# A change to a kernel

A Trainium2 kernel in Tile. Each change is traced through the code before it is run; then its result is given, and at the end why.

## The inputs

The reference program's inputs, by name, type and shape:

~~~text
x: float32 [8, 256, 512]
pos_BxS: int32 [8, 256]
cond_2048: float32 [8, 512]
mask_1x1xSxS_ff0: float32 [1, 1, 256, 256]
L0_cond_ln1_w: float32 [512]
L0_cond_ln1_tw: float32 [512, 512]
L0_cond_ln2_w: float32 [512]
L0_cond_ln2_tw: float32 [512, 512]
L0_cond_Wq: float32 [512, 512]
L0_cond_Wk: float32 [64, 512]
L0_cond_Wv: float32 [64, 512]
L0_cond_Wo: float32 [512, 512]
L0_cond_Wg: float32 [2048, 512]
L0_cond_Wu: float32 [2048, 512]
L0_cond_Wd: float32 [512, 2048]
L1_cond_Wqkv: float32 [1536, 512]
L1_cond_q_bias: float32 [512]
L1_cond_v_bias: float32 [512]
L1_cond_scale_mul_log: float32 [1, 16, 1, 1]
L1_cond_Wproj: float32 [512, 512]
L1_cond_bproj: float32 [512]
L1_cond_Wada: float32 [3072, 512]
L1_cond_bada: float32 [3072]
L1_cond_Wfc1: float32 [2048, 512]
L1_cond_bfc1: float32 [2048]
L1_cond_Wfc2: float32 [512, 2048]
L1_cond_bfc2: float32 [512]
L2_cond_W_ada: float32 [1024, 512]
L2_cond_b_ada: float32 [1024]
L2_cond_Wq: float32 [512, 512]
L2_cond_Wkd: float32 [128, 512]
L2_cond_Wku: float32 [128, 128]
L2_cond_Wvu: float32 [128, 128]
L2_cond_Wo: float32 [512, 512]
L3_cond_W1: float32 [8, 64, 256]
L3_cond_b1: float32 [8, 256]
L3_cond_W2: float32 [8, 256, 64]
L3_cond_b2: float32 [8, 64]
L3_cond_emb_W: float32 [512, 1024]
L3_cond_emb_b: float32 [1024]
L3_cond_ln_g: float32 [512]
L3_cond_ln_b: float32 [512]
L3_cond_out_W: float32 [512, 512]
L3_cond_out_b: float32 [512]
~~~

## The kernel

This version passes the check below. Parts that the changes do not touch are left out, as marked.

~~~python
import math
from contextlib import ExitStack
import numpy as np
import concourse.bacc as bacc
import concourse.bass as bass
import concourse.tile as tile
from concourse import mybir
from concourse.bass_utils import run_bass_kernel_spmd
from concourse.masks import make_identity
F32 = mybir.dt.float32
I32 = mybir.dt.int32
AF = mybir.ActivationFunctionType
ALU = mybir.AluOpType
AX = mybir.AxisListType
PSUM = bass.MemoryType.PSUM
P = 128
B, S, D = 8, 256, 512
NT = B * S // P
TB = S // P
KC = D // P
BIG = 3.0e38
BUFS = {"mm": 2}
MASKED = -1.0e30
VEC = {}
# ... lines 25 to 36 stand in the diff
HIGH, _rest = [], PERIOD
for _lsb in (8, 1, -6, -13, -20):
    HIGH.append(_bits(_rest, _lsb))
    _rest -= HIGH[-1]
HIGH.append(_rest)
LOW, _rest = [], 2 * math.pi
for _lsb in (-9, -21):
    LOW.append(_bits(_rest, _lsb))
# ... lines 45 to 56 left out
def constants():
    f32 = np.float32
    freqs = (f32(1.0) / f32(10000.0) ** (np.arange(0, 32, 2, dtype=f32) / f32(32))).astype(f32)
    ang = np.arange(S, dtype=f32)[:, None] * freqs[None, :]
    cos = np.cos(ang.astype(np.float64)).astype(f32)
    sin = np.sin(ang.astype(np.float64)).astype(f32)
# ... lines 63 to 66 left out
    mask = np.where(hidden, f32(MASKED), f32(0.0))
    mask = np.concatenate([mask[:P, :P], mask[P:, :]], 1)
# ... lines 69 to 73 left out
def layout(inputs):
    a = {k: np.asarray(v) for k, v in inputs.items()}
    def t(name):
        return np.ascontiguousarray(a[name].T)
    def col(v):
        return v.reshape(-1, P).T
    def grouped(w):
        return w.reshape(4, 4, 32, D).transpose(1, 0, 2, 3).reshape(D, D)
    bada = a["L1_cond_bada"].reshape(6, D)
    vec = {
# ... lines 84 to 93 stand in the diff
    return {
        "x": np.ascontiguousarray(a["x"].reshape(B * S, D)),
        "posT": np.ascontiguousarray(a["pos_BxS"].reshape(NT, P).T),
        "condT": np.ascontiguousarray(a["cond_2048"].T),
        "bias": np.ascontiguousarray(a["mask_1x1xSxS_ff0"].reshape(S, S)),
        "vec": np.ascontiguousarray(np.concatenate([vec[k] for k in VEC], 1)),
        "rows": np.ascontiguousarray(np.stack([rows[k] for k in ROWS])),
# ... lines 101 to 123 left out
class Program:
    def __init__(self, ctx, tc, d, out):
        self.ctx, self.tc, self.nc, self.d, self.out = ctx, tc, tc.nc, d, out
        self.n = 0
    def pool(self, ctx, name, bufs=1, psum=False):
        return ctx.enter_context(
            self.tc.tile_pool(
                name=name, bufs=bufs, reuse_waits="tile", **({"space": PSUM} if psum else {})
            )
        )
    def t(self, pool, shape, tag, bufs=None, dtype=F32):
        self.n += 1
        bufs = bufs or BUFS.get(tag)
        kw = {} if bufs is None else {"bufs": bufs}
        return pool.tile(list(shape), dtype, tag=tag, name=f"{tag}_{self.n}", **kw)
    def setup(self):
        nc, d, ctx = self.nc, self.d, self.ctx
        self.const = self.pool(ctx, "const")
        self.xp = self.pool(ctx, "xp")
        self.wqkvp = self.pool(ctx, "wqkvp")
        self.wop = self.pool(ctx, "wop")
        self.wbigp = self.pool(ctx, "wbigp")
# ... lines 146 to 153 left out
        nc.sync.dma_start(self.inv_freq, d["inv_freq"].to_broadcast([P, 32]))
        self.ident = self.t(c, [P, P], "ident")
        make_identity(nc, self.ident)
# ... lines 157 to 159 left out
        nc.gpsimd.memset(self.half_pi, math.pi / 2)
        self.x = [self.t(self.xp, [P, D], f"x{i}") for i in range(NT)]
        self.mod0 = self.t(c, [P, 8, B], "mod0")
# ... lines 163 to 169 stand in the diff
        self.nc.sync.dma_start(self.x[i], self.d["x"][i * P : (i + 1) * P, :])
    def load(self, out, name):
        self.nc.sync.dma_start(out, self.d[name].rearrange("(k p) f -> p k f", p=P))
    def v(self, name):
        at, n = VEC[name]
        return self.vec[:, at : at + n]
    def vb(self, name):
        n = VEC[name][1]
        return self.v(name).unsqueeze(2).to_broadcast([P, n, B])
    def row(self, pool, name):
        t = self.t(pool, [P, D], f"row_{name}")
        i = ROWS.index(name)
        self.nc.sync.dma_start(t, self.d["rows"][i : i + 1, :].to_broadcast([P, D]))
        return t
# ... lines 184 to 200 left out
    def ada_0(self, ps):
        nc = self.nc
        m = self.modulation(ps, self.ada01, 0, 8, self.condT)
        at = VEC["ln1_w"][0]
        ln_w = self.vec[:, at : at + 8].unsqueeze(2).to_broadcast([P, 8, B])
        nc.vector.scalar_tensor_tensor(self.mod0, m, 1.0, ln_w, ALU.add, ALU.mult)
    def ada_1_load(self):
        for i in range(3):
            self.nc.sync.dma_start(
                self.ada01[:, :, 1024 * (i + 1) : 1024 * (i + 2)],
                self.d["wada1T"][:, 1024 * i : 1024 * (i + 1)].rearrange("(k p) f -> p k f", p=P),
# ... lines 212 to 233 stand in the diff
        )
        nc.vector.tensor_tensor(self.mod1[:, 8:16, :], m[:, 8:16, :], self.vb("bshift"), ALU.add)
    def ada_23_load(self):
        w = self.t(self.wbigp, [P, KC, 4096], "wbig")
        self.load(w[:, :, 0:1024], "wada2T")
        self.load(w[:, :, 1024:2048], "emb_W")
        self.ada23 = w
    def ada_23(self, ps):
        nc = self.nc
        m = self.modulation(ps, self.ada23, 0, 8, self.condT)
        b = self.vb("b_ada")
        nc.vector.scalar_tensor_tensor(
            self.mod2[:, 0:4, :], m[:, 0:4, :], 1.0, b[:, 0:4, :], ALU.add, ALU.add
        )
        nc.vector.tensor_tensor(self.mod2[:, 4:8, :], m[:, 4:8, :], b[:, 4:8, :], ALU.add)
        m = self.modulation(ps, self.ada23, 1024, 8, self.scondT)
        b = self.vb("emb_b")
        s = self.t(self.const, [P, 8, B], "eo")
        nc.vector.scalar_tensor_tensor(
            s[:, 0:4, :], m[:, 0:4, :], 1.0, b[:, 0:4, :], ALU.add, ALU.add
        )
        nc.vector.tensor_tensor(s[:, 4:8, :], m[:, 4:8, :], b[:, 4:8, :], ALU.add)
        nc.vector.tensor_tensor(self.mod3[:, 0:4, :], s[:, 0:4, :], self.vb("ln_g"), ALU.mult)
        nc.vector.tensor_tensor(self.mod3[:, 4:8, :], s[:, 0:4, :], self.vb("ln_b"), ALU.mult)
        nc.vector.tensor_tensor(
            self.mod3[:, 4:8, :], self.mod3[:, 4:8, :], s[:, 4:8, :], ALU.add
# ... lines 260 to 268 stand in the diff
        if rms:
            nc.vector.scalar_tensor_tensor(
                r, mv[:, 0:1], mv[:, 0:1], mv[:, 1:2], ALU.mult, ALU.add
            )
            nc.gpsimd.tensor_scalar(r, r, eps, None, ALU.add)
            nc.gpsimd.tensor_tensor(r, r, self.neg_half[:, 0:1], ALU.pow)
            nc.gpsimd.tensor_scalar(n, x, r, None, ALU.mult)
        else:
            nc.gpsimd.tensor_scalar(r, mv[:, 1:2], eps, None, ALU.add)
            nc.gpsimd.tensor_tensor(r, r, self.neg_half[:, 0:1], ALU.pow)
            nc.gpsimd.tensor_scalar(n, x, mv[:, 0:1], r, ALU.subtract, ALU.mult)
        return n
    def copy(self, i, out, in_, scale=None):
        if i % 2 == 0:
            if scale is None:
                self.nc.vector.tensor_copy(out, in_)
            else:
                self.nc.vector.tensor_scalar(out, in_, scale, None, ALU.mult)
        elif scale is None:
            self.nc.scalar.copy(out, in_)
        else:
            self.nc.scalar.activation(out, in_, AF.Copy, scale=scale)
    def modulated(self, i, out, in_, scale, shift):
        if shift is None:
            self.copy(i, out, in_, scale)
        elif i % 2 == 0:
            self.nc.vector.tensor_scalar(out, in_, scale, shift, ALU.mult, ALU.add)
        else:
            self.nc.scalar.activation(out, in_, AF.Identity, bias=shift, scale=scale)
    def feature_major(self, ps, tag, rows, hT, evacuate):
        per = min(len(rows) * P, 512)
        fit = 512 // per
        for c0 in range(0, KC, fit):
            m = self.t(ps, [P, 512], tag)
            for c in range(fit):
                for j, r in enumerate(rows):
                    self.nc.tensor.transpose(
                        m[:, c * per + j * P : c * per + (j + 1) * P],
                        r[:, (c0 + c) * P : (c0 + c + 1) * P],
                        self.ident,
                    )
            for c in range(fit):
                for b in range(per // S):
                    evacuate(
                        c0 + c + b,
                        hT[:, c0 + c, b * S : (b + 1) * S],
                        m[:, c * per + b * S : c * per + (b + 1) * S],
# ... lines 316 to 323 stand in the diff
            scale = mod[:, scale_at + c, b0 + b : b0 + b + 1]
            shift = None if shift_at is None else mod[:, shift_at + c, b0 + b : b0 + b + 1]
            self.modulated(i, out, in_, scale, shift)
        self.feature_major(ps, tag, rows, hT, evacuate)
        return hT
    def product(self, out, lhsT, rhs, n=KC):
        for k in range(n):
            self.nc.tensor.matmul(out, lhsT(k), rhs(k), start=(k == 0), stop=(k == n - 1))
    def rope(self, pool, in_, cos, sin, heads, half):
        nc = self.nc
        w = heads * 2 * half
        a = self.t(pool, [P, D], "rope_a", 2)
        b = self.t(pool, [P, D], "rope_b", 2)
        def halves(t):
            return t[:, :w].rearrange("p (h t e) -> p h t e", t=2, e=half)
        def spread(t, s):
            return t[:, s, :].unsqueeze(1).to_broadcast([P, heads, half])
        q, av, bv = halves(in_), halves(a), halves(b)
        for s in range(2):
# ... lines 343 to 462 stand in the diff
        cos = self.t(pool, [P, NT, 1, 32], "cos0")
        sin = self.t(pool, [P, NT, 2, 32], "sin0")
        nc.scalar.activation(sin[:, :, 1, :], ang, AF.Sin)
        nc.scalar.activation(sin[:, :, 0, :], ang, AF.Sin, scale=-1.0)
        nc.scalar.activation(rest, ang, AF.Abs)
        nc.scalar.activation(cos[:, :, 0, :], rest, AF.Sin, bias=self.half_pi, scale=-1.0)
        return cos, sin
    def layer0_attention(self):
        nc = self.nc
        with ExitStack() as ctx:
# ... lines 473 to 477 left out
            w = self.t(self.wqkvp, [P, KC, 1536], "wqkv")
            self.load(w[:, :, 0:512], "wq0T")
            self.load(w[:, :, 512:640], "wkv0T")
            wo = self.t(self.wop, [P, KC, D], "wo")
            self.load(wo, "wo0T")
            for i in range(TB, 2 * TB):
                self.load_x(i)
# ... lines 485 to 500 stand in the diff
                    sn = sin[:, i, :, :]
                    tok = slice(t * P, (t + 1) * P)
                    q = self.t(ps, [P, 512], "mm")
                    self.product(q, lambda k: hT[:, k, tok], lambda k: w[:, k, 0:512])
# ... lines 505 to 510 stand in the diff
                    )
                    ka, kb = self.rope(pool, kv, cs, sn, 1, 32)
                    nc.scalar.copy(v[:, t, :], kv[:, 64:128])
# ... lines 514 to 519 stand in the diff
                            m[:, c * P : (c + 1) * P], qr[:, c * P : (c + 1) * P], self.ident
                        )
                    self.copy(
                        t, qT[:, :, tok], m.rearrange("p (c q) -> p c q", c=KC), 0.125
                    )
# ... lines 525 to 531 stand in the diff
                    o = self.t(ps, [P, 512], "mm")
                    self.product(
# ... lines 534 to 560 stand in the diff
        views = []
        for i, name in enumerate(names):
            n = self.d[name].shape[0] // P
            view = flat[:, 8192 * i : 8192 * (i + 1)].rearrange("p (k f) -> p k f", k=n)
            self.load(view, name)
            views.append(view)
        self.big = views
    def mlp(self, ps, n_tiles, width, unit, down, h, finish):
        nc = self.nc
        ahead = h(0)
        for c in range(NT // n_tiles):
            hT = ahead
# ... lines 573 to 580 left out
            last = None
            for i in range(n):
# ... lines 583 to 585 left out
                last = a
                if i == 1 and c + 1 < NT // n_tiles:
                    ahead = h(c + 1)
# ... lines 589 to 591 left out
    def layer0_mlp(self):
        nc = self.nc
        with ExitStack() as ctx:
# ... lines 595 to 600 left out
            def h(c):
                return self.h(
                    pool, ps, "tr", range(4 * c, 4 * c + 4), 1e-6, self.mod0, 4, None, rms=True,
                    bufs=2,
                )
            def unit(hT, i):
                cols = slice(i * P, (i + 1) * P)
# ... lines 608 to 614 left out
                nc.vector.tensor_tensor(a, s, u, ALU.mult)
                return a
            def finish(i, o):
                nc.vector.tensor_tensor(self.x[i], self.x[i], o, ALU.add)
            self.mlp(ps, 4, 2048, unit, wd, h, finish)
    def load_layer1(self):
        self.w1qkv = self.t(self.wqkvp, [P, KC, 1536], "wqkv")
# ... lines 622 to 638 stand in the diff
    def layer1_attention(self):
        nc, d = self.nc, self.d
        with ExitStack() as ctx:
            pool = self.pool(ctx, "a1")
# ... lines 643 to 649 stand in the diff
                bias.rearrange("p (q k) -> p q k", q=TB),
                d["bias"].rearrange("(q p) k -> p q k", p=P),
            )
            sm = self.t(pool, [P, 16], "sm")
            nc.sync.dma_start(sm, d["sm_log"].to_broadcast([P, 16]))
            nc.vector.tensor_scalar(sm, sm, float(np.log(np.float32(100.0))), None, ALU.min)
            nc.scalar.activation(sm, sm, AF.Exp)
# ... lines 657 to 669 stand in the diff
                        m = self.t(ps, [P, 512], "mm")
                        self.product(
                            m, lambda k: hT[:, k, tok], lambda k: w[:, k, i * D : (i + 1) * D]
# ... lines 673 to 733 stand in the diff
            pool = self.pool(ctx, "m1")
            ps = self.pool(ctx, "m1ps", psum=True)
            w1, w2 = self.big
            bfc2 = self.row(pool, "bfc2")
            bfc1 = self.v("bfc1")
            self.load_layer2()
            def h(c):
                return self.h(
                    pool, ps, "tr", range(4 * c, 4 * c + 4), 1e-6, self.mod1, 4, 12, bufs=2
                )
# ... lines 744 to 751 left out
            gammas = {}
            def finish(i, o):
                b, t = divmod(i, TB)
                if t == 0:
                    gammas[b] = self.gamma(pool, ps, "tr", b, 1)
                self.gated(pool, self.x[i], o, bfc2, gammas[b])
# ... lines 758 to 766 left out
    def layer2(self):
        nc, d = self.nc, self.d
        with ExitStack() as ctx:
            pool = self.pool(ctx, "a2")
            ps = self.pool(ctx, "a2ps", psum=True)
            w, wo = self.w2, self.w2o
            rope = self.t(pool, [P, TB, 2, 2, 16], "rope2")
            nc.sync.dma_start(
                rope.rearrange("p t c s e -> p t c (s e)"), d["rope2"]
            )
# ... lines 777 to 784 stand in the diff
                m = self.t(ps, [P, 512], "mm")
# ... lines 786 to 791 stand in the diff
                    q = self.t(ps, [P, 512], "mm")
                    self.product(q, lambda k: hT[:, k, tok], lambda k: w[:, k, 0:512])
# ... lines 794 to 799 stand in the diff
                    )
                    ka, kb = self.rope(pool, kv, cs, sn, 4, 16)
# ... lines 802 to 807 stand in the diff
                            m[:, c * P : (c + 1) * P], qr[:, c * P : (c + 1) * P], self.ident
                        )
                    self.copy(
                        t, qT[:, :, tok], m.rearrange("p (c q) -> p c q", c=KC),
                        1.0 / math.sqrt(32.0),
                    )
# ... lines 814 to 820 stand in the diff
                    o = self.t(ps, [P, 512], "mm")
                    self.product(
# ... lines 823 to 847 stand in the diff
        self.nc.sync.dma_start(self.w3a, self.d["w1"])
        self.w3b = w[:, 1024:2048].rearrange("p (e f l) -> p e f l", e=8, f=2)
# ... lines 850 to 853 left out
        self.w3o = w[:, 2048:4096].rearrange("p (k f) -> p k f", k=KC)
        self.load(self.w3o, "out_W")
    def layer3(self):
# ... lines 857 to 859 left out
        b1 = self.v("b1")
        with ExitStack() as ctx:
            pool = self.pool(ctx, "l3")
            ps = self.pool(ctx, "l3ps", psum=True)
            b2 = self.row(pool, "b2")
            out_b = self.row(pool, "out_b")
            def experts(c):
                xT = self.t(pool, [P, KC, n_tiles * P], "xT", 2)
                rows = [self.x[n_tiles * c + t] for t in range(n_tiles)]
# ... lines 869 to 872 left out
                def hidden(e):
                    k, j = divmod(e, 2)
                    rows = slice(64 * j, 64 * j + 64)
                    got = []
# ... lines 877 to 888 left out
                def project(e, g):
                    for t in range(n_tiles):
                        for f in range(2):
                            nc.tensor.matmul(
                                ys[t][:, 64 * e : 64 * e + 64],
                                g[f][:, t * P : (t + 1) * P],
                                self.w3b[:, e, f, :],
                                start=(f == 0),
                                stop=(f == 1),
                            )
                last = hidden(0)
                for e in range(1, 8):
                    ahead = hidden(e)
                    project(e - 1, last)
                    last = ahead
                project(7, last)
                got = []
# ... lines 906 to 910 left out
            def styled(c, ys):
                rows = [self.normed(pool, y, 1e-5) for y in ys]
                sT = self.t(pool, [P, KC, n_tiles * P], "sT", 1)
                b0 = c * n_tiles // TB
                def evacuate(i, out, in_, k, b):
                    at = b0 + b
                    nc.scalar.activation(
                        out, in_, AF.Silu,
                        bias=self.mod3[:, 4 + k, at : at + 1],
                        scale=self.mod3[:, k, at : at + 1],
# ... lines 921 to 932 left out
            ready = experts(0)
            for c in range(n_chunks):
                ys = ready
                if c + 1 < n_chunks:
                    ready = experts(c + 1)
# ... lines 938 to 962 left out
~~~

## The check

Each version is built for the chip and then run in the instruction-level simulator with its race detector on. The run must end, and the outputs must be finite and agree with the reference within bounds. A version can fail by a data race, a semaphore race, a deadlock, NaN or inf, wrong values, a read of memory that it has not written, or a refusal by the build. The simulator fills memory that was never written with NaN and refuses most reads of bytes that still belong to an earlier tile. Tile gives a tile its slot at its first write; tiles of one tag take their slots in the order in which the code first writes them, while other ready work may be reordered; a deadlock over slots is found when the kernel is built. The race detector takes semaphore waits and drains, with what follows from them, as order. Queue order serves between TensorE's matmuls and transposes, except in the row-tile case below; on another engine it does not order a compute instruction's write after an earlier compute instruction's read, whatever the distance. It also counts as data races, when nothing orders them, two engines on one PSUM bank and 32-partition quadrant, reads included; two matmuls from different row tiles of one tiling mode into one bank and quadrant; and two Pool instructions in which different Q7 cores both read or both write the same 16 partitions, the cores being counted from each operand's start partition. A wait on an engine's compute instruction covers its earlier compute instructions. Most reads of SBUF or PSUM bytes last written under another tensor's name are refused, padding included.

## Change 1, to the kernel above

~~~diff
--- before.py
+++ after.py
@@ -25,12 +25,12 @@
 _at = 0
 for _name, _n in (
     ("ln1_w", 4), ("ln2_w", 4), ("bscale", 8), ("bshift", 8), ("bfc1", 16), ("b_ada", 8),
-    ("emb_b", 8), ("ln_g", 4), ("ln_b", 4), ("b1", 16),
+    ("emb_b", 8), ("ln_g", 4), ("ln_b", 4), ("b1", 16), ("v_bias", 4),
 ):
     VEC[_name] = (_at, _n)
     _at += _n
 N_VEC = _at
-ROWS = ("q_bias", "v_bias", "bproj", "bfc2", "b2", "out_b", "bgamma1", "bgamma2")
+ROWS = ("q_bias", "bproj", "bfc2", "b2", "out_b", "bgamma1", "bgamma2")
 def _bits(v, lsb):
     return math.floor(v / 2.0**lsb) * 2.0**lsb
 PERIOD = 4096 * 2 * math.pi
@@ -84,10 +84,10 @@
         "ln1_w": col(a["L0_cond_ln1_w"]), "ln2_w": col(a["L0_cond_ln2_w"]),
         "bscale": col(bada[2:4]), "bshift": col(bada[4:6]), "bfc1": col(a["L1_cond_bfc1"]),
         "b_ada": col(a["L2_cond_b_ada"]), "emb_b": col(a["L3_cond_emb_b"]),
-        "ln_g": col(a["L3_cond_ln_g"]), "ln_b": col(a["L3_cond_ln_b"]), "b1": col(a["L3_cond_b1"]),
+        "ln_g": col(a["L3_cond_ln_g"]), "ln_b": col(a["L3_cond_ln_b"]), "b1": col(a["L3_cond_b1"]), "v_bias": col(a["L1_cond_v_bias"]),
     }
     rows = {
-        "q_bias": a["L1_cond_q_bias"], "v_bias": a["L1_cond_v_bias"], "bproj": a["L1_cond_bproj"],
+        "q_bias": a["L1_cond_q_bias"], "bproj": a["L1_cond_bproj"],
         "bfc2": a["L1_cond_bfc2"], "b2": a["L3_cond_b2"].reshape(-1), "out_b": a["L3_cond_out_b"],
         "bgamma1": bada[0], "bgamma2": bada[1],
     }
@@ -163,7 +163,7 @@
         self.mod1 = self.t(c, [P, 16, B], "mod1")
         self.mod2 = self.t(c, [P, 8, B], "mod2")
         self.mod3 = self.t(c, [P, 8, B], "mod3")
-        self.gammas = self.t(c, [B, 2, D], "gammas")
+        self.gammas = self.t(c, [64, D], "gammas")
         self.scondT = self.t(c, [P, KC, B], "scondT")
         nc.scalar.activation(self.scondT, self.condT, AF.Silu)
     def load_x(self, i):
@@ -212,22 +212,26 @@
             )
     def ada_1(self, pool, ps):
         nc = self.nc
-        bg = self.t(pool, [B, 2, D], "bgamma", 1)
-        i = ROWS.index("bgamma1")
-        nc.sync.dma_start(
-            bg, self.d["rows"][i : i + 2, :].unsqueeze(0).to_broadcast([B, 2, D])
-        )
+        for g in range(2):
+            i = ROWS.index("bgamma1") + g
+            nc.sync.dma_start(
+                self.gammas[32 * g : 32 * g + B, :],
+                self.d["rows"][i : i + 1, :].to_broadcast([B, D]),
+            )
         for g in range(2):
             m = self.t(ps, [P, D], "mm")
             for k in range(KC):
                 nc.tensor.matmul(
-                    m[:B, :],
+                    m[32 * g : 32 * g + B, :],
                     self.scondT[:, k, :],
                     self.ada01[:, k, 1024 + g * D : 1024 + (g + 1) * D],
                     start=(k == 0),
                     stop=(k == KC - 1),
                 )
-            nc.vector.tensor_tensor(self.gammas[:, g, :], m[:B, :], bg[:, g, :], ALU.add)
+            rows = slice(32 * g, 32 * g + B)
+            nc.vector.tensor_tensor(
+                self.gammas[rows, :], m[rows, :], self.gammas[rows, :], ALU.add
+            )
         m = self.modulation(ps, self.ada01, 2048, 16, self.scondT)
         nc.vector.scalar_tensor_tensor(
             self.mod1[:, 0:8, :], m[:, 0:8, :], 1.0, self.vb("bscale"), ALU.add, ALU.add
@@ -260,9 +264,9 @@
         )
     def normed(self, pool, x, eps, rms=False, bufs=4):
         nc = self.nc
-        st = self.t(pool, [P, 6], "st", 4)
-        mv = self.t(pool, [P, 2], "mv", 4)
-        r = self.t(pool, [P, 1], "r", 4)
+        st = self.t(pool, [P, 6], "st", 3)
+        mv = self.t(pool, [P, 2], "mv", 3)
+        r = self.t(pool, [P, 1], "r", 3)
         n = self.t(pool, [P, D], "n", bufs)
         nc.vector.bn_stats(st, x)
         nc.vector.bn_aggr(mv, st)
@@ -316,8 +320,18 @@
                         c0 + c,
                         b,
                     )
-    def h(self, pool, ps, tag, tiles, eps, mod, scale_at, shift_at, rms=False, bufs=1):
-        rows = [self.normed(pool, self.x[i], eps, rms, len(tiles)) for i in tiles]
+    def h(self, *args, **kw):
+        steps = self.h_steps(*args, **kw)
+        while True:
+            try:
+                next(steps)
+            except StopIteration as end:
+                return end.value
+    def h_steps(self, pool, ps, tag, tiles, eps, mod, scale_at, shift_at, rms=False, bufs=1,
+                n_bufs=None):
+        n_bufs = n_bufs or len(tiles)
+        rows = [self.normed(pool, self.x[i], eps, rms, n_bufs) for i in tiles]
+        yield
         hT = self.t(pool, [P, KC, len(tiles) * P], "hT", bufs)
         b0 = tiles[0] // TB
         def evacuate(i, out, in_, c, b):
@@ -343,120 +357,170 @@
             nc.vector.tensor_tensor(av[:, :, s, :], q[:, :, s, :], spread(cos, s), ALU.mult)
             nc.vector.tensor_tensor(bv[:, :, s, :], q[:, :, 1 - s, :], spread(sin, s), ALU.mult)
         return a[:, :w], b[:, :w]
-    def attend(self, pool, ps, n_heads, hd, scores, value, ctxT, key_tiles=(2, 2), biased=None):
-        nc = self.nc
-        lag = 2
+    def attend(self, pool, ps, n_groups, hd, project, value, finish, key_tiles=(2, 2), biased=None,
+               offset=None):
+        nc = self.nc
         per = P // hd
+        nch = 4 // per
         wide = [n * P for n in key_tiles]
         at = [0, wide[0]]
         total = sum(wide)
-        live = {}
-        acc = {}
-        def softmax(h):
-            s = self.t(ps, [P, 512], "sc", 3)
-            lhsT, rhs = scores(h)
-            for q in range(TB):
-                nc.tensor.matmul(
-                    s[:, at[q] : at[q] + wide[q]], lhsT(q), rhs(wide[q]), start=True, stop=True
+        pairs = [(k, q) for k in range(TB) for q in range(TB) if k < key_tiles[q]]
+        back, got = [], {}
+        ctx = {}
+        def some(n):
+            while n > 0 and back:
+                if next(back[0], back) is back:
+                    back.pop(0)
+                else:
+                    n -= 1
+        def scored(b, g):
+            lhs_rhs = [got[b][0](g, j) for j in range(4)]
+            s = [self.t(ps, [P, 512], "sc", 4) for _ in range(4)]
+            rows = P // hd
+            for j0 in range(0, 4, rows):
+                for q in range(TB):
+                    for j in range(j0, j0 + rows):
+                        lhsT, rhs = lhs_rhs[j]
+                        nc.tensor.matmul(
+                            s[j][:, at[q] : at[q] + wide[q]], lhsT(q), rhs(wide[q]),
+                            start=True, stop=True,
+                        )
+            return s
+        def softmax(s):
+            tot = self.t(pool, [P, 4, TB], "tot", 3)
+            inv = self.t(pool, [P, 4, TB], "inv", 3)
+            lows = self.t(pool, [P, 4, TB], "low", 3)
+            ps_ = []
+            for j in range(4):
+                p = self.t(pool, [P, total], "p", 6)
+                low = lows[:, j, :]
+                if biased is None:
+                    nc.vector.tensor_reduce(
+                        low, s[j].rearrange("p (q k) -> p q k", q=TB), AX.X, ALU.max, negate=True
+                    )
+                for q in range(TB):
+                    cols = slice(at[q], at[q] + wide[q])
+                    src, sign = s[j], 1.0
+                    if biased is not None:
+                        nc.vector.tensor_tensor_reduce(
+                            p[:, cols], s[j][:, cols], biased[:, cols], -1.0, BIG, ALU.add,
+                            ALU.min, low[:, q : q + 1],
+                        )
+                        src, sign = p, -1.0
+                    nc.scalar.activation(
+                        p[:, cols], src[:, cols], AF.Exp, bias=low[:, q : q + 1], scale=sign,
+                        accum_out=tot[:, j, q : q + 1],
+                    )
+                ps_.append(p)
+                if j % 2 == 1:
+                    nc.vector.reciprocal(inv[:, j - 1 : j + 1, :], tot[:, j - 1 : j + 1, :])
+                    for i in (j - 1, j):
+                        by = inv[:, i, :]
+                        if i % 2 == 0 and wide[0] == wide[1]:
+                            view = ps_[i].rearrange("p (q k) -> p q k", q=TB)
+                            nc.gpsimd.tensor_tensor(
+                                view, view, by.unsqueeze(2).to_broadcast([P, TB, wide[0]]),
+                                ALU.mult,
+                            )
+                            continue
+                        for q in range(TB):
+                            cols = slice(at[q], at[q] + wide[q])
+                            nc.vector.tensor_scalar(
+                                ps_[i][:, cols], ps_[i][:, cols], by[:, q : q + 1], None, ALU.mult
+                            )
+            return ps_
+        def turned(j, p):
+            m = self.t(ps, [P, 512], "pT", 2)
+            for n, (k, q) in enumerate(pairs):
+                nc.tensor.transpose(
+                    m[:, n * P : (n + 1) * P],
+                    p[:, at[q] + k * P : at[q] + (k + 1) * P],
+                    self.ident,
                 )
-            p = self.t(pool, [P, total], "p", lag + 1)
-            low = self.t(pool, [P, TB], "low", 6)
-            tot = self.t(pool, [P, TB], "tot", 6)
-            inv = self.t(pool, [P, TB], "inv", 6)
-            if biased is None:
-                nc.vector.tensor_reduce(
-                    low, s.rearrange("p (q k) -> p q k", q=TB), AX.X, ALU.max, negate=True
-                )
-            for q in range(TB):
-                cols = slice(at[q], at[q] + wide[q])
-                src, sign = s, 1.0
-                if biased is not None:
-                    nc.vector.tensor_tensor_reduce(
-                        p[:, cols], s[:, cols], biased[:, cols], -1.0, BIG, ALU.add, ALU.min,
-                        low[:, q : q + 1],
-                    )
-                    src, sign = p, -1.0
-                nc.scalar.activation(
-                    p[:, cols], src[:, cols], AF.Exp, bias=low[:, q : q + 1], scale=sign,
-                    accum_out=tot[:, q : q + 1],
-                )
-            nc.vector.reciprocal(inv, tot)
-            for q in range(TB):
-                cols = slice(at[q], at[q] + wide[q])
-                nc.vector.tensor_scalar(p[:, cols], p[:, cols], inv[:, q : q + 1], None, ALU.mult)
-            live[h] = p
-        def weighted(h):
-            p = live.pop(h)
-            m = self.t(ps, [P, 512], "pT", 2)
-            cols, n = {}, 0
-            for k in range(TB):
-                for q in range(TB):
-                    if k < key_tiles[q]:
-                        cols[k, q] = n
-                        nc.tensor.transpose(
-                            m[:, n : n + P], p[:, at[q] + k * P : at[q] + (k + 1) * P], self.ident
+            pT = self.t(pool, [P, total], "pTs", 4)
+            self.copy(j, pT, m[:, :total])
+            return pT
+        def weighted(b, g, pT):
+            o = self.t(ps, [P, 512], "mm")
+            for c in range(nch):
+                for k in range(TB):
+                    mine = [n for n, (kk, q) in enumerate(pairs) if kk == k]
+                    q0 = pairs[mine[0]][1]
+                    for i in range(per):
+                        j = c * per + i
+                        nc.tensor.matmul(
+                            o[i * hd : (i + 1) * hd, c * S + q0 * P : (c + 1) * S],
+                            value(got[b][1], g, j, k),
+                            pT[j][:, mine[0] * P : (mine[-1] + 1) * P],
+                            start=(k == 0),
+                            stop=(k == TB - 1),
+                            skip_group_check=True,
                         )
-                        n += P
-            pT = self.t(pool, [P, total], "pTs", 2)
-            self.copy(h, pT, m[:, :total])
-            c, j = divmod(h, per)
-            if j == 0:
-                acc[c] = self.t(ps, [P, 512], "av", 1)
-            o = acc[c][j * hd : (j + 1) * hd, :]
-            if key_tiles == (TB,) * TB:
-                for k in range(TB):
-                    nc.tensor.matmul(
-                        o[:, :S], value(h, k), pT[:, k * S : (k + 1) * S],
-                        start=(k == 0), stop=(k == TB - 1),
-                    )
+            out = ctx[b][:, g * nch : (g + 1) * nch, :]
+            in_ = o[:, : nch * S].rearrange("p (c q) -> p c q", c=nch)
+            if offset is None:
+                self.copy(g, out, in_)
             else:
-                for q in range(TB):
-                    for k in range(key_tiles[q]):
-                        nc.tensor.matmul(
-                            o[:, q * P : (q + 1) * P],
-                            value(h, k),
-                            pT[:, cols[k, q] : cols[k, q] + P],
-                            start=(k == 0),
-                            stop=(k == key_tiles[q] - 1),
-                        )
-            if j == per - 1:
-                self.copy(c + 1, ctxT[:, c, :], acc.pop(c)[:, :S])
-        for i in range(n_heads + lag):
-            if i < n_heads:
-                softmax(i)
-            if i >= lag:
-                weighted(i - lag)
+                self.modulated(g, out, in_, 1.0, offset[:, g : g + 1])
+        back.append(project(0, got))
+        last = None
+        for i in range(B * n_groups + 1):
+            if i < B * n_groups:
+                b, g = divmod(i, n_groups)
+                if g == 0:
+                    some(1000)
+                    if b + 1 < B:
+                        back.append(project(b + 1, got))
+                    ctx[b] = self.t(pool, [P, KC, S], "ctxT", 1)
+                ahead = (b, g, softmax(scored(b, g)))
+                some(1)
+            else:
+                ahead = None
+            if last is not None:
+                b, g, ps_ = last
+                pT = []
+                for j in range(4):
+                    pT.append(turned(j, ps_[j]))
+                    some(16 // n_groups // 4 if j % 2 == 0 else 1)
+                weighted(b, g, pT)
+                some(1)
+                if g == n_groups - 1:
+                    back.insert(0, finish(b, ctx.pop(b)))
+                    got.pop(b)
+            last = ahead
+        some(1000)
     def angles(self, pool, tmp):
         nc = self.nc
         shape = [P, NT, 32]
         pos = self.t(tmp, [P, NT], "posf")
         nc.vector.tensor_copy(pos, self.pos)
-        ang = self.t(tmp, shape, "ang")
+        ang = self.t(tmp, shape, "p", 6)
         nc.vector.tensor_tensor(
             ang,
             pos.unsqueeze(2).to_broadcast(shape),
             self.inv_freq.unsqueeze(1).to_broadcast(shape),
             ALU.mult,
         )
-        def rounded(tag, of, period):
-            k = self.t(tmp, shape, tag)
+        def rounded(of, period):
+            k = self.t(tmp, shape, "p", 6)
             nc.vector.tensor_scalar(k, of, 1.0 / period, ROUND, ALU.mult, ALU.add)
             nc.vector.tensor_scalar(k, k, ROUND, None, ALU.subtract)
             return k
         def less(out, k, c):
             nc.vector.scalar_tensor_tensor(out, k, -c, ang, ALU.mult, ALU.add)
-        high = rounded("high", ang, PERIOD)
+        high = rounded(ang, PERIOD)
         for c in HIGH[:3]:
             less(ang, high, c)
-        rest = self.t(tmp, shape, "rest")
+        rest = self.t(tmp, shape, "p", 6)
         less(rest, high, sum(HIGH[3:]))
-        low = rounded("low_k", rest, 2 * math.pi)
+        low = rounded(rest, 2 * math.pi)
         for k, c in (
             (low, LOW[0]), (high, HIGH[3]), (low, LOW[1]), (high, HIGH[4]), (low, LOW[2]),
             (high, HIGH[5]),
         ):
             less(ang, k, c)
-        fold = rounded("low_k", ang, 2 * math.pi)
+        fold = rounded(ang, 2 * math.pi)
         less(ang, fold, LOW[0])
         less(ang, fold, LOW[1] + LOW[2])
         nc.vector.tensor_scalar(ang, ang, PI_BELOW, -PI_BELOW, ALU.min, ALU.max)
@@ -485,16 +549,16 @@
             self.ada_1_load()
             for i in range(2 * TB, NT):
                 self.load_x(i)
-            with ExitStack() as tmp:
-                cos, sin = self.angles(pool, self.pool(tmp, "ang"))
+            cos, sin = self.angles(pool, pool)
             self.ada_0(ps)
-            def project(b):
-                hT = self.h(
+            def project(b, got):
+                hT = yield from self.h_steps(
                     pool, ps, "mm", [TB * b, TB * b + 1], 1e-6, self.mod0, 0, None, rms=True
                 )
                 qT = self.t(pool, [P, KC, S], "qT", 2)
                 kT = self.t(pool, [P, S], "kT", 2)
                 v = self.t(pool, [P, TB, 64], "v", 2)
+                turn = []
                 for t in range(TB):
                     i = TB * b + t
                     cs = cos[:, i, 0:1, :].to_broadcast([P, 2, 32])
@@ -505,6 +569,7 @@
                     qa, qb = self.rope(pool, q, cs, sn, 8, 32)
                     qr = self.t(pool, [P, D], "qr", 2)
                     nc.gpsimd.tensor_tensor(qr, qa, qb, ALU.add)
+                    yield
                     kv = self.t(ps, [P, 512], "mm")
                     self.product(
                         kv[:, 0:128], lambda k: hT[:, k, tok], lambda k: w[:, k, 512:640]
@@ -514,6 +579,9 @@
                     kr = self.t(pool, [P, 2, 64], "kr", 2)
                     for s in range(2):
                         nc.gpsimd.tensor_tensor(kr[:, s, :], ka, kb, ALU.add)
+                    turn.append((t, tok, qr, kr))
+                    yield
+                for t, tok, qr, kr in turn:
                     m = self.t(ps, [P, 512], "mm")
                     for c in range(KC):
                         nc.tensor.transpose(
@@ -525,7 +593,21 @@
                     m = self.t(ps, [P, 512], "mm")
                     nc.tensor.transpose(m[:, :P], kr.rearrange("p s e -> p (s e)"), self.ident)
                     self.copy(t + 1, kT[:, tok], m[:, :P])
-                return qT, kT, v
+                    yield
+                if b == 0:
+                    self.ada_1(pool, ps)
+                    self.ada_23_load()
+                if b == 1:
+                    self.ada_23(ps)
+                    self.load_big("wgT", "wuT")
+                def scores(g, j):
+                    c, i = divmod(4 * g + j, 2)
+                    rows = slice(64 * i, 64 * i + 64)
+                    return (
+                        lambda q: qT[rows, c, q * P : (q + 1) * P],
+                        lambda n: kT[rows, 0:n],
+                    )
+                got[b] = (scores, v)
             def finish(b, ctxT):
                 for t in range(TB):
                     x = self.x[TB * b + t]
@@ -534,27 +616,8 @@
                         o, lambda k: ctxT[:, k, t * P : (t + 1) * P], lambda k: wo[:, k, :]
                     )
                     nc.vector.tensor_tensor(x, x, o, ALU.add)
-            ready = project(0)
-            for b in range(B):
-                qT, kT, v = ready
-                if b + 1 < B:
-                    ready = project(b + 1)
-                if b == 0:
-                    self.ada_1(pool, ps)
-                    self.ada_23_load()
-                if b == 1:
-                    self.ada_23(ps)
-                    self.load_big("wgT", "wuT")
-                def scores(h):
-                    c, j = divmod(h, 2)
-                    rows = slice(64 * j, 64 * j + 64)
-                    return (
-                        lambda q: qT[rows, c, q * P : (q + 1) * P],
-                        lambda n: kT[rows, 0:n],
-                    )
-                ctxT = self.t(pool, [P, KC, S], "ctxT", 2)
-                self.attend(pool, ps, 8, 64, scores, lambda h, k: v[:, k, :], ctxT)
-                finish(b, ctxT)
+                    yield
+            self.attend(pool, ps, 2, 64, project, lambda v, g, j, k: v[:, k, :], finish)
     def load_big(self, *names):
         w = self.t(self.wbigp, [P, KC, 4096], "wbig")
         flat = w.rearrange("p k f -> p (k f)")
@@ -622,17 +685,20 @@
         self.load(self.w1qkv, "wqkvT")
         self.w1o = self.t(self.wop, [P, KC, D], "wo")
         self.load(self.w1o, "wprojT")
-    def gamma(self, pool, ps, tag, b, g):
-        pick = self.t(pool, [B, P], "pick", 1)
-        self.nc.vector.tensor_copy(pick, self.ident[0:B, b : b + 1].to_broadcast([B, P]))
+    def gamma(self, pool, ps, tag, b, g, pick_tag="pick", pick_bufs=1):
+        rows = slice(32 * g, 32 * g + B)
+        pick = self.t(pool, [64, P], pick_tag, pick_bufs)[rows, :]
+        self.nc.vector.tensor_copy(
+            pick, self.ident[rows, 32 * g + b : 32 * g + b + 1].to_broadcast([B, P])
+        )
         m = self.t(ps, [P, 512], tag)
-        self.nc.tensor.matmul(m, pick, self.gammas[:, g, :], start=True, stop=True)
+        self.nc.tensor.matmul(m, pick, self.gammas[rows, :], start=True, stop=True)
         t = self.t(pool, [P, D], "gamma", 1)
         self.nc.scalar.copy(t, m)
         return t
-    def gated(self, pool, x, o, bias, gamma):
-        nc = self.nc
-        y = self.t(pool, [P, D], "y", 2)
+    def gated(self, pool, x, o, bias, gamma, tag="y", bufs=2):
+        nc = self.nc
+        y = self.t(pool, [P, D], tag, bufs)
         nc.vector.tensor_tensor(y, o, bias, ALU.add)
         nc.gpsimd.tensor_tensor(y, y, gamma, ALU.mult)
         nc.gpsimd.tensor_tensor(x, x, y, ALU.add)
@@ -643,7 +709,6 @@
             ps = self.pool(ctx, "a1ps", psum=True)
             w, wo = self.w1qkv, self.w1o
             q_bias = self.row(pool, "q_bias")
-            v_bias = self.row(pool, "v_bias")
             bproj = self.row(pool, "bproj")
             bias = self.t(pool, [P, TB * S], "bias")
             nc.sync.dma_start(
@@ -657,13 +722,14 @@
             self.load_big("wfc1T", "wfc2T")
             def heads(t):
                 return t.rearrange("p (h e) -> p h e", e=32)
-            def project(b):
-                hT = self.h(
-                    pool, ps, "mm", [TB * b, TB * b + 1], 1e-6, self.mod1, 0, 8
+            def project(b, got):
+                hT = yield from self.h_steps(
+                    pool, ps, "mm", [TB * b, TB * b + 1], 1e-6, self.mod1, 0, 8, n_bufs=3
                 )
                 qT = self.t(pool, [P, KC, S], "qT", 2)
                 kT = self.t(pool, [P, KC, S], "kT", 2)
                 v = self.t(pool, [P, TB, D], "v", 2)
+                turn = []
                 for t in range(TB):
                     tok = slice(t * P, (t + 1) * P)
                     def part(i):
@@ -673,61 +739,60 @@
                         )
                         return m
                     ss = self.t(pool, [P, 32], "ss", 2)
-                    sq = self.t(pool, [P, D], "sq", 1)
+                    sq = self.t(pool, [P, D], "n", 3)
                     q = part(0)
                     qs = self.t(pool, [P, D], "qs", 2)
                     nc.vector.tensor_tensor(qs, q, q_bias, ALU.add)
                     nc.scalar.activation(sq, qs, AF.Square)
                     nc.vector.tensor_reduce(ss[:, 0:16], heads(sq), AX.X, ALU.add)
+                    yield
                     k_ = part(1)
-                    ks = self.t(pool, [P, D], "ks", 1)
+                    ks = self.t(pool, [P, D], "ks", 2)
                     nc.scalar.copy(ks, k_)
-                    sq = self.t(pool, [P, D], "sq", 1)
+                    sq = self.t(pool, [P, D], "n", 3)
                     nc.scalar.activation(sq, ks, AF.Square)
                     nc.vector.tensor_reduce(ss[:, 16:32], heads(sq), AX.X, ALU.add)
                     nc.gpsimd.tensor_scalar(ss, ss, 1e-24, None, ALU.max)
                     nc.gpsimd.tensor_tensor(ss, ss, self.neg_half, ALU.pow)
                     nc.gpsimd.tensor_tensor(ss[:, 0:16], ss[:, 0:16], sm, ALU.mult)
-                    vp = part(2)
-                    nc.vector.tensor_tensor(v[:, t, :], vp, v_bias, ALU.add)
-                    for y, yT, at in ((qs, qT, 0), (ks, kT, 16)):
+                    for y, at in ((qs, 0), (ks, 16)):
                         by = ss[:, at : at + 16].unsqueeze(2).to_broadcast([P, 16, 32])
                         nc.gpsimd.tensor_tensor(heads(y), heads(y), by, ALU.mult)
+                    yield
+                    vp = part(2)
+                    self.copy(t, v[:, t, :], vp)
+                    turn.append((t, tok, qs, ks))
+                    yield
+                for t, tok, qs, ks in turn:
+                    for y, yT, at in ((qs, qT, 0), (ks, kT, 1)):
                         m = self.t(ps, [P, 512], "mm")
                         for c in range(KC):
                             nc.tensor.transpose(
                                 m[:, c * P : (c + 1) * P], y[:, c * P : (c + 1) * P], self.ident
                             )
-                        self.copy(
-                            t + at // 16, yT[:, :, tok], m.rearrange("p (c q) -> p c q", c=KC)
-                        )
-                return qT, kT, v
+                        self.copy(t + at, yT[:, :, tok], m.rearrange("p (c q) -> p c q", c=KC))
+                        yield
+                def scores(g, j):
+                    rows = slice(32 * j, 32 * j + 32)
+                    return (
+                        lambda q: qT[rows, g, q * P : (q + 1) * P],
+                        lambda n: kT[rows, g, 0:n],
+                    )
+                got[b] = (scores, v)
             def finish(b, ctxT):
-                gamma = self.gamma(pool, ps, "mm", b, 0)
+                gamma = self.gamma(pool, ps, "mm", b, 0, "n", 3)
                 for t in range(TB):
                     o = self.t(ps, [P, 512], "mm")
                     self.product(
                         o, lambda k: ctxT[:, k, t * P : (t + 1) * P], lambda k: wo[:, k, :]
                     )
-                    self.gated(pool, self.x[TB * b + t], o, bproj, gamma)
-            ready = project(0)
-            for b in range(B):
-                qT, kT, v = ready
-                if b + 1 < B:
-                    ready = project(b + 1)
-                def scores(h):
-                    c, j = divmod(h, 4)
-                    rows = slice(32 * j, 32 * j + 32)
-                    return (
-                        lambda q: qT[rows, c, q * P : (q + 1) * P],
-                        lambda n: kT[rows, c, 0:n],
-                    )
-                ctxT = self.t(pool, [P, KC, S], "ctxT", 1)
-                self.attend(
-                    pool, ps, 16, 32, scores, lambda h, k: v[:, k, h * 32 : (h + 1) * 32], ctxT,
-                    biased=bias,
-                )
-                finish(b, ctxT)
+                    self.gated(pool, self.x[TB * b + t], o, bproj, gamma, "n", 3)
+                    yield
+            def value(v, g, j, k):
+                return v[:, k, (4 * g + j) * 32 : (4 * g + j + 1) * 32]
+            self.attend(
+                pool, ps, 4, 32, project, value, finish, biased=bias, offset=self.v("v_bias")
+            )
     def layer1_mlp(self):
         nc = self.nc
         with ExitStack() as ctx:
@@ -777,8 +842,10 @@
             mask = self.t(pool, [P, 384], "mask")
             nc.sync.dma_start(mask, d["mask2"])
             self.load_layer3()
-            def project(b):
-                hT = self.h(pool, ps, "mm", [TB * b, TB * b + 1], 1e-5, self.mod2, 0, 4)
+            def project(b, got):
+                hT = yield from self.h_steps(
+                    pool, ps, "mm", [TB * b, TB * b + 1], 1e-5, self.mod2, 0, 4
+                )
                 qT = self.t(pool, [P, KC, S], "qT", 2)
                 kT = self.t(pool, [P, S], "kT", 2)
                 v = self.t(pool, [P, TB, P], "v", 2)
@@ -786,6 +853,8 @@
                 self.product(m[:, :S], lambda k: w[:, k, 512:640], lambda k: hT[:, k, :])
                 cT = self.t(pool, [P, S], "cT", 2)
                 nc.scalar.copy(cT, m[:, :S])
+                yield
+                turn = []
                 for t in range(TB):
                     cs, sn = rope[:, t, 0, :, :], rope[:, t, 1, :, :]
                     tok = slice(t * P, (t + 1) * P)
@@ -794,6 +863,7 @@
                     qa, qb = self.rope(pool, q, cs, sn, 16, 16)
                     qr = self.t(pool, [P, D], "qr", 2)
                     nc.gpsimd.tensor_tensor(qr, qa, qb, ALU.add)
+                    yield
                     kv = self.t(ps, [P, 512], "mm")
                     nc.tensor.matmul(
                         kv[:, 0:256], cT[:, tok], w[:, 0, 640:896], start=True, stop=True
@@ -802,6 +872,9 @@
                     nc.scalar.copy(v[:, t, :], kv[:, 128:256])
                     kr = self.t(pool, [P, P], "kr", 2)
                     nc.gpsimd.tensor_tensor(kr, ka, kb, ALU.add)
+                    turn.append((t, tok, qr, kr))
+                    yield
+                for t, tok, qr, kr in turn:
                     m = self.t(ps, [P, 512], "mm")
                     for c in range(KC):
                         nc.tensor.transpose(
@@ -814,7 +887,14 @@
                     m = self.t(ps, [P, 512], "mm")
                     nc.tensor.transpose(m[:, :P], kr, self.ident)
                     self.copy(t + 1, kT[:, tok], m[:, :P])
-                return qT, kT, v
+                    yield
+                def scores(g, j):
+                    rows = slice(32 * j, 32 * j + 32)
+                    return (
+                        lambda q: qT[rows, g, q * P : (q + 1) * P],
+                        lambda n: kT[rows, 0:n],
+                    )
+                got[b] = (scores, v)
             def finish(b, ctxT):
                 for t in range(TB):
                     x = self.x[TB * b + t]
@@ -823,25 +903,11 @@
                         o, lambda k: ctxT[:, k, t * P : (t + 1) * P], lambda k: wo[:, k, :]
                     )
                     nc.vector.tensor_tensor(x, x, o, ALU.add)
-            ready = project(0)
-            for b in range(B):
-                qT, kT, v = ready
-                if b + 1 < B:
-                    ready = project(b + 1)
-                def scores(h):
-                    j, g = divmod(h, 4)
-                    rows = slice(32 * g, 32 * g + 32)
-                    return (
-                        lambda q: qT[rows, j, q * P : (q + 1) * P],
-                        lambda n: kT[rows, 0:n],
-                    )
-                ctxT = self.t(pool, [P, KC, S], "ctxT", 2)
-                self.attend(
-                    pool, ps, 16, 32, scores,
-                    lambda h, k: v[:, k, (h % 4) * 32 : (h % 4 + 1) * 32], ctxT,
-                    key_tiles=(1, 2), biased=mask,
-                )
-                finish(b, ctxT)
+                    yield
+            self.attend(
+                pool, ps, 4, 32, project, lambda v, g, j, k: v[:, k, j * 32 : (j + 1) * 32],
+                finish, key_tiles=(1, 2), biased=mask,
+            )
     def load_layer3(self):
         w = self.t(self.wbigp, [P, KC, 4096], "wbig").rearrange("p k f -> p (k f)")
         self.w3a = w[:, 0:1024].rearrange("p (c f) -> p c f", c=4)
~~~

### Trace

1. Hunks in order.
 - VEC/ROWS, `layout`: `v_bias` becomes four columns of `vec` and leaves `rows`.
 - `setup`, `ada_1`, `gamma`: `gammas` becomes [64, D], group g on partitions 32g to 32g+7; `pick` is a row slice of a [64, P] tile.
 - `normed`: `st`, `mv`, `r` go from 4 slots to 3.
 - `h_steps`: generator form of `h`, with a yield after the norms.
 - `attend`: groups of four heads; tags `sc` 4, `pT` 2, `mm` 2, `p` 6, `pTs` 4, `tot`/`inv`/`low` 3, `ctxT` 1; generators run by `some`.
 - `angles`: its tiles move to tag `p`.
 - Layers 0, 1 and 2: `project` and `finish` become generators; `qT`, `kT`, `v` keep 2 slots; layer 1 shares tag `n` at 3 slots.

2. `v_bias`. `col` puts feature 128c+p at column c, partition p. In layer 1, head 4g+j gives chunk g, partition 32j+e, which is feature 128g+32j+e. Softmax weights sum to one, so adding the bias to the context equals adding it to v. `rows` and ROWS lose the same name, and `bgamma1`, `bgamma2` stay next to each other. This closes.

3. `gammas`. The DMA writes 8 partitions at 32g; the matmul writes `m[32 * g : 32 * g + B, :]`; the add reads and writes the same rows. One operand is PSUM and one SBUF. `gamma` takes `self.ident[rows, 32 * g + b : ...]`, a one in row 32g+b only, so the selection is right. K is 8 at row tile 32g, and the output is a fresh slot whose earlier occupant must have been evacuated first. No different-row-tile pair overlaps.

4. PSUM banks in attention: `sc` 4 + `pT` 2 + `mm` 2 = 8, the eight banks per partition that the Trainium skill's PSUM page gives. In `scored` with hd 32, row tiles 0, 32, 64, 96 go to s[0] to s[3], separate banks. With hd 64, rows 0 and 64 alternate over s[0], s[1], then s[2], s[3]. Each bank sees one row tile per occupancy.

5. Accumulation in `weighted`. For hd 64, c = 0 runs k = 0, 1 completely before c = 1 starts. The `start` of c = 1 clears the bits of finished columns only, and the skill's PSUM page says that such a clear leaves the data. For hd 32 each i has its own quadrant. For key_tiles (1, 2), pairs are (0,0), (0,1), (1,1); k = 1 adds columns P to 2P from pT block 2. Values are right.

6. Slots of `p`: is four live plus four ahead in six slots a cycle? Group i's third `p` waits for `turned(0, ...)` of the previous group, the fourth for `turned(1, ...)`. Those transposes need two `pT` slots whose copies belong to an older group, and `p` values normalised earlier. Other ready work may be reordered, so these can precede the waiting writes. `p` alone does not close a cycle. In `angles`, five tiles (ang, high, rest, low, fold) fit six slots.

7. Slots of `v`, layer 0, run by hand (n_groups = 2). i = 0: `some(1000)` finishes `project(0)`, writing v(0); `project(1)` is appended; group (0,0) is scored; `some(1)` takes step 1 (norms) of `project(1)`. i = 1: (0,1) is scored; `weighted(0, 0)` runs among steps of `project(1)`. i = 2: b = 1, g = 0; `some(1000)` finishes `project(1)`, so v(1) is written; `back.append(project(b + 1, got))` adds `project(2)`. Group (1,0) is scored; `some(1)` takes its norms. Now `last` is (0, 1), whose `weighted` has not been written yet.

8. Still i = 2. After `turned(0, ...)` the call is `some(16 // n_groups // 4 ...)` = `some(2)`. Step 2 of `project(2)` does hT, q for t = 0, rope and qr. Step 3 does kv for t = 0 and `nc.scalar.copy(v[:, t, :], kv[:, 64:128])`, the first write of v(2). The tag is `self.t(pool, [P, TB, 64], "v", 2)`. The slots hold v(0) and v(1). v(1) is needed by batch 1. v(0) is still read by `value(got[b][1], g, j, k)` in `weighted(0, 1, pT)`, later in this iteration. So the copy waits for that `weighted`.

9. Can `weighted(0, 1)` overtake the copy? It begins with `o = self.t(ps, [P, 512], "mm")`, and `BUFS = {"mm": 2}`. Code order of `mm` first writes from there: kv(t=0) in step 3, q(t=1) in step 4 after `turned(1)`, kv(t=1) in step 5 and the qr transpose of step 6 after `turned(2)`, further transposes in step 6 and in step 7 after `turned(3)`, and then o.
 kv(t=0) keeps a bank until the blocked copy reads it. q(t=1) can be drained by rope. kv(t=1) then takes that other bank, and its only release also includes a copy into v(2), blocked likewise. Both `mm` banks are now held.
 The next transpose finds no slot, and o stands after it in the same tag, so it cannot be first-written earlier.

10. The cycle: o waits for an `mm` slot; the slots wait for the copies of kv into v(2); the copies wait for the release of v(0); that release waits for the matmuls into o. Reordering other work does not break it, since first writes within one tag keep code order. It does not depend on which free bank is chosen.

11. Is qT or kT blocked too? qT(0) and kT(0) are last read in `scored(0, 1)` at i = 1, before `project(2)` begins, so those are free. Only `v` is read after the scores. The replaced form ran `project(b + 1)` while only v(b) was live, two tiles for two slots; the new interleaving makes three.

12. Layers 1 and 2 (n_groups = 4, one step per `some`). Layer 1: step 4, after `turned(2)`, copies vp into v(b+2) before `weighted(b, 3)`; vp holds one bank and step 5's q can drain through the other, so o could still get a bank there. Layer 2: the norms are step 1, cT step 2, q step 3 and kv step 4, which again writes v(b+2) early, while the other bank can drain. These are less certain but secondary.

13. Tag `n` in layer 1 at 3 slots: norms hold two until the transposes of step 2; squares, `pick` and `y` are consumed inside their own steps, and `finish` is inserted after step 5 or later. That closes. `hT` with one slot closes, because `project(b+2)` starts only after `some(1000)` has emptied `back`.

14. Weighing: the numbers, banks and partitions hold as far as printed. The `v`/`mm` cycle in layer 0 at i = 2 is certain on every schedule and lies in lines that are visible. The SBUF total cannot be formed from the printed lines. The forecast is a slot deadlock found when the kernel is built.

Verdict before the run: it deadlocks (chance of passing: 4 in 100).

### Result

The version deadlocked.

~~~text
DeadlockException: Deadlock detected!
Tile wqkv_667_2613 (needed by I-2614, InstDMACopy from kernel.py::172) is waiting for a slot of tag 'wqkv' of pool 'wqkvp' (bufs=1); all of that tag's slots are held by wqkv_31_121.
Tile wo_668_2615 (needed by I-2616, InstDMACopy from kernel.py::172) is waiting for a slot of tag 'wo' of pool 'wop' (bufs=1); all of that tag's slots are held by wo_32_124.
Tile n_319_1313 (needed by I-1319, InstTensorScalarPtr from kernel.py::279) is waiting for a slot of tag 'n' of pool 'a0' (bufs=2); all of that tag's slots are held by n_242_1034, n_246_1044.
Tile r_399_1601 (needed by I-1605, InstTensorScalarPtr from kernel.py::274) is waiting for a slot of tag 'r' of pool 'a0' (bufs=3); all of that tag's slots are held by r_318_1312, r_322_1322, r_395_1591.
Tile mv_548_2148 (needed by I-2152, InstBNStatsAggregate from kernel.py::272) is waiting for a slot of tag 'mv' of pool 'a0' (bufs=3); all of that tag's slots are held by mv_398_1600, mv_471_1869, mv_475_1879.
Tile v_177_796 (needed by I-821, InstTensorCopy from kernel.py::578) is waiting for a slot of tag 'v' of pool 'a0' (bufs=2); all of that tag's slots are held by v_116_522, v_55_247.
Tile mm_198_867 (needed by I-868, InstMatmult from kernel.py::587) is waiting for a slot of tag 'mm' of pool 'a0ps' (bufs=2); all of that tag's slots are held by mm_182_810, mm_194_852.
Tile pT_222_967 (needed by I-968, InstMatmult from kernel.py::436) is waiting for a slot of tag 'pT' of pool 'a0ps' (bufs=2); all of that tag's slots are held by pT_217_947, pT_220_960.
Tile pTs_218_952 (needed by I-953, InstTensorCopy from kernel.py::288) is waiting for a slot of tag 'pTs' of pool 'a0' (bufs=4); all of that tag's slots are held by pTs_171_777, pTs_187_830, pTs_193_850, pTs_201_881.
Tile wbig_1029_4095 (needed by I-4096, InstDMACopy from kernel.py::172) is waiting for a slot of tag 'wbig' of pool 'wbigp' (bufs=1); all of that tag's slots are held by wbig_148_699.
[cut]
~~~

## Trying a fix

Steps 8 to 10 found it: v_177 waits behind v_55 and v_116, mm_198 behind mm_182 and mm_194. Layer 0 needs a third `v` slot; more `mm` banks would exceed PSUM. Layer 2 gets one too; layer 1's second bank drains, and its 4 KiB slot risks space.

~~~diff
--- before.py
+++ after.py
@@ -558,5 +558,5 @@
                 qT = self.t(pool, [P, KC, S], "qT", 2)
                 kT = self.t(pool, [P, S], "kT", 2)
-                v = self.t(pool, [P, TB, 64], "v", 2)
+                v = self.t(pool, [P, TB, 64], "v", 3)
                 turn = []
                 for t in range(TB):
@@ -849,5 +849,5 @@
                 qT = self.t(pool, [P, KC, S], "qT", 2)
                 kT = self.t(pool, [P, S], "kT", 2)
-                v = self.t(pool, [P, TB, P], "v", 2)
+                v = self.t(pool, [P, TB, P], "v", 3)
                 m = self.t(ps, [P, 512], "mm")
                 self.product(m[:, :S], lambda k: w[:, k, 512:640], lambda k: hT[:, k, :])
~~~

With three slots the copies of kv into v(2) no longer wait for the weighted sum of v(0), so both `mm` banks drain and o gets one. The cost is 512 bytes per partition in layer 0 and 1 KiB in layer 2, whose pools look smaller than layer 1's. The main risks are layer 1, where vp holds one bank and o needs the other, and a race that the deadlock hid. Chance of passing: 76 in 100.

The patched version passed the check.

The run confirms the third `v` slot in layer 0 and, with layer 1 kept at two, that nothing else there stops the check; it was not run on a chip. The patch cures the fault for the check, giving up no overlap, only SBUF: 512 bytes and 1 KiB per partition. Layer 2's hunk was not tested alone, so its need is unproven. The space remarks on layer 1 and on the pool sizes guessed at left-out lines.

## Why change 1 failed

The deciding rule, that first writes within one tag keep code order, is Tile's, as the check states it. It keeps `weighted(0, 1)` from taking an `mm` bank ahead of the projection's tiles. Before the change `project(b + 1)` was written whole before `attend` of batch b, when v(b - 1) had already been read for the last time, and the context accumulated in tag `av`, apart from `mm`.

On a chip. The build stops while the instructions are being ordered, so no program exists and nothing reaches a chip.

The trace in hindsight. The forecast was right. Steps 8 to 10 decided it.

Step 7 is false in "`some(1000)` finishes `project(1)`" and in "`weighted(0, 0)` runs among steps of `project(1)`": the generator yields seven times. One step goes at i = 0. At i = 1 one follows the scores, two follow `turned(0)`, one `turned(1)`, two `turned(2)`, and the call after `turned(3)` exhausts it. So `project(1)` ends at i = 1 before `weighted(0, 0)`, and v(1) is written in that iteration. The cycle is unaffected.

Step 12's doubt is settled for layer 1: the patched version leaves its `v` at two slots with the same early overlap and passes, as the reading of the second bank suggested. For layer 2 it stays open, since the patched version gives that layer a third slot.

To carry over. When projection steps are interleaved with a lagging consumer, count live tiles up to each tag's last read, which may come after a later batch's first write. Then check whether a blocked write keeps occupied the slots, in PSUM or SBUF, that this last read needs, in code order of first writes.
